# A change to a kernel

A Trainium2 kernel in raw Bass. Each change is traced through the code before it is run; then its result is given, and at the end why.

## The inputs

The reference program's inputs, by name, type and shape:

~~~text
x: float32 [16, 256, 256]
ctx_2048: float32 [16, 256, 512]
mask_BxS2_if0: int32 [16, 256]
mask_BxS2_fk1: float32 [16, 256]
g_xattn: float32 [2]
g_ffn: float32 [2]
L0_xattn_W_in: float32 [256, 256]
L0_xattn_b_in: float32 [256]
L0_xattn_g_res: float32 [256]
L0_xattn_g_init: float32 [512]
L0_ffn_cn_w1: float32 [256, 256]
L0_ffn_cn_b1: float32 [256]
L0_ffn_cn_w2: float32 [256, 128]
L0_ffn_cn_b2: float32 [128]
L0_ffn_cn_w3: float32 [128, 64]
L0_ffn_cn_b3: float32 [64]
L0_ffn_cn_w4: float32 [64, 1]
L0_ffn_cn_b4: float32 [1]
L0_ffn_gc_w1: float32 [256, 128]
L0_ffn_gc_b1: float32 [128]
L0_ffn_gc_w2: float32 [128, 64]
L0_ffn_gc_b2: float32 [64]
L0_ffn_gc_w3: float32 [64, 1]
L0_ffn_gc_b3: float32 [1]
L0_ffn_adaptive_range: float32 [1]
L1_xattn_W_src: float32 [512, 512]
L1_xattn_b_src: float32 [512]
L1_xattn_W_tgt: float32 [256, 256]
L1_xattn_b_tgt: float32 [256]
L1_xattn_W_out: float32 [256, 512]
L1_xattn_b_out: float32 [256]
L1_ffn_U1: float32 [256, 64]
L1_ffn_V1: float32 [64, 1024]
L1_ffn_b1: float32 [1024]
L1_ffn_U2: float32 [1024, 64]
L1_ffn_V2: float32 [64, 256]
L1_ffn_b2: float32 [256]
~~~

## The kernel

This version passes the check below. Parts that the changes do not touch are left out, as marked.

~~~python
import math
from contextlib import ExitStack
import numpy as np
import concourse.bass as bass
from concourse import mybir
F32 = mybir.dt.float32
F32R = mybir.dt.float32r
I32 = mybir.dt.int32
BF16 = mybir.dt.bfloat16
ALU = mybir.AluOpType
ACT = mybir.ActivationFunctionType
AXIS = mybir.AxisListType
P = 128
B, S, D, DC = 16, 256, 256, 512
TILES = B * S // P
TS = S // P
DK = D // P
FK = DC // P
GROUP = 512
GT = GROUP // P
HALF = GROUP // 2
NG = B * S // GROUP
HEADS, HD = 8, 32
QH = 4
# ... lines 25 to 45 left out
SCALE = 1.0 / math.sqrt(HD)
PARTS = 4
# ... lines 48 to 60 stand in the diff
    return 0 <= p < PAIRS and p % PAIR_ROUND < 2
def leaves(p):
# ... lines 63 to 78 left out
def need(eng, sem, count):
    if isinstance(count, int) and count <= 0:
        return
    eng.wait_ge(sem, count)
def need_alone(eng, sem, count, passed):
    if isinstance(count, int):
        return need(eng, sem, count)
    eng.wait_ge(sem, count)
    eng.sem_inc(passed, 1)
# ... lines 88 to 95 left out
def over_batches(eng, body):
    for b in range(HEAD):
        body(b, b % 2)
    with eng.Fori(HEAD // 2, B // 2 - 1) as i:
        body(2 * i, 0)
        body(2 * i + 1, 1)
    for b in range(B - 2, B):
# ... lines 103 to 110 stand in the diff
    return isinstance(b, int) and b == n - 1
def is_at(b, n):
    return isinstance(b, int) and b == n
def is_first(b):
    return isinstance(b, int) and b == 0
def build(nc, x, ctx_in, lens, mask, g_xattn, g_ffn, w_in, b_in, g_res, g_init,
# ... lines 117 to 122 left out
    with ExitStack() as whole:
        def sb(name, shape, dt=F32, stack=whole):
            return stack.enter_context(nc.sbuf_tensor(name, shape, dt))
        def sem(name):
            return whole.enter_context(nc.semaphore(name))
        banks = whole.enter_context(nc.psum_tensor("bank", [P, 8, 512], F32))
        bank = [banks[:, i, :] for i in range(8)]
# ... lines 130 to 132 left out
        ident = sb("ident", [P, P])
# ... lines 134 to 150 left out
        bk_col = sb("bk_col", [P, DK])
        bq_col = sb("bq_col", [P, DK])
# ... lines 153 to 239 left out
        with ExitStack() as st:
            sb("raw_first", [P, 74 * KB // 4], F32, st)
            wsrc_raw = sb("wsrc_raw", [P, FK, DC], F32, st)
            wtgt_raw = sb("wtgt_raw", [P, DK, D], F32, st)
# ... lines 244 to 255 stand in the diff
            c_xnTq = sb("c_xnTq", [P, DK, S], F32, st)
            c_kT = sb("c_kT", [P, DK, S], F32, st)
            c_qT = sb("c_qT", [P, DK, S], F32, st)
# ... lines 259 to 267 stand in the diff
            d_xn = [sb(f"d_xn{s}", [P, GT, D], F32, st) for s in range(2)]
            d_pT = [sb("d_pT0", [P, GROUP], F32R, st)]
            sb("c_last", [P, 72 * KB // 4], F32, st)
# ... lines 271 to 286 left out
        s_passed = sem("waits_passed")
# ... lines 288 to 302 left out
        b_back, b_x2 = sem("b_result_in_psum"), sem("b_x_updated")
# ... lines 304 to 306 left out
        c_xn_ok, c_ctxT_ps, c_ctxT_ok, c_xnT_ps, c_xnTq_ok, c_xnT_ok = (sem("c_" + n) for n in (
            "xn_ready", "ctxT_in_psum", "ctxT_copied", "xnT_in_psum", "xnTq_copied", "xnT_copied"))
        c_k_ps, c_k_ok, c_q_ps, c_q_ok, c_v_ps, c_vraw, c_v_ok = (sem("c_" + n) for n in (
# ... lines 310 to 320 stand in the diff
        s_v1, d_phi = sem("v1_parts_ready"), sem("d_lowrank_high_ready")
        d_xn_ok, d_xT_ps, d_xT_ok, d_p_ps, d_p_ok, d_h_ps, d_h_ok = (sem("d_" + n) for n in (
# ... lines 323 to 326 left out
            "bias_added", "stored"))
        def column(v):
# ... lines 329 to 334 stand in the diff
            (gres_row[:], g_res.rearrange("(c p) -> c p", p=P)),
            (win_raw[:], w_in.rearrange("(c p) e -> p c e", p=P)),
# ... lines 337 to 346 stand in the diff
        ]
        loads_b = [
# ... lines 349 to 367 left out
        weight_turns = ([(wsrc_raw, o, f, wsrcT) for f in range(FK) for o in range(FK)]
                        + [(wtgt_raw, o, f, wtgtT) for f in range(DK) for o in range(DK)]
                        + [(wout_raw, o, f, woutT) for f in range(2 * DK) for o in range(DK)])
        WT_BANKS = len(weight_turns) // 4
        WT_AT = {7: range(0, 2), 8: range(2, 4), 9: range(4, WT_BANKS)}
# ... lines 373 to 382 stand in the diff
            sp.dma_start(lens_i[:], lens).then_inc(s_lens, 16)
            def weights_in(loads, done):
                for dst, src in loads:
                    sp.dma_start(dst, src, allow_slow_non_contiguous=True).then_inc(done, 16)
            def x_in(i, first, last):
                sp.dma_start(x_sb[:, TS * first:TS * last, :].rearrange("p (b k) d -> p b k d", k=TS),
                             x_dram[first:last].rearrange("b p k d -> p b k d")).then_inc(s_x_in[i], 16)
            def stream_a(b):
                need(sp, a_u_ok, b - CTXS + 1)
                need(sp, a_ssqd, b - CTXS + 1)
                sp.dma_start(a_ctx[b % CTXS][:], ctx_dram[b]).then_inc(a_ctx_in[b % CTXS], 16)
# ... lines 394 to 409 left out
            sp.wait_ge(a_out_ps, 10)
            weights_in(loads_c, s_wc)
            weights_in(loads_d, s_wd)
            sp.wait_ge(a_out_ps, B)
# ... lines 414 to 443 stand in the diff
                             .rearrange("p (c k) d -> p c k d", k=TS)).then_inc(d_stored, 16)
            def store_half(n, half):
                sp.wait_ge(d_y_ok, 2 * n + half + 1)
                sp.dma_start(out_dram[n][:, half:half + 1], x_sb[:, GT * n + TS * half:GT * n + TS * (half + 1), :]
# ... lines 448 to 452 left out
            sp.wait_ge(d_stored, 16 * (NG + 1))
        @block.gpsimd
        def _(pool):
            nc.gpsimd.memset(ident[:], 0.0).then_inc(s_zero, 1)
# ... lines 457 to 480 left out
            def next_stats(b, s, tiles, mv, tmp, nstat, npre, nnext, count):
                need_alone(pool, nstat, count, s_passed)
                nc.gpsimd.tensor_scalar(tmp[:], mv[:, :, 1], LN_EPS, None, ALU.add).then_inc(npre, 1)
                nc.gpsimd.tensor_copy(mu[:, bass.ds(tiles * b, tiles)], mv[:, :, 0]).then_inc(nnext, 1)
                need(pool, npre, count)
                nc.gpsimd.tensor_tensor(rstd[:, bass.ds(tiles * b, tiles)], tmp[:],
                                        neg_half[:, 0:tiles], ALU.pow).then_inc(nnext, 1)
            def scales_a(b):
# ... lines 489 to 496 left out
                nc.gpsimd.tensor_scalar(a_tmp[r][:, TS:2 * TS], a_ssq[r][:], 1.0 / DC, RMS_EPS,
                                        ALU.mult, ALU.add).then_inc(a_pre, 1)
# ... lines 499 to 501 left out
                nc.gpsimd.tensor_tensor(a_off[r][:], a_neg[r][:], a_scl[r][:, 0:TS], ALU.mult).then_inc(a_scale, 1)
# ... lines 503 to 510 left out
            def bias_a(b):
                pool.wait_ge(a_xs_ok, b + 1)
                xb = x_sb[:, TS * b:TS * (b + 1), :]
                nc.gpsimd.tensor_tensor(xb, xb, bin_b[:].unsqueeze(1).to_broadcast([P, TS, D]),
                                        ALU.add).then_inc(a_xb, 1)
# ... lines 516 to 545 left out
            def bias_c(b):
                need(pool, c_xn_ok, b + 1)
                xb = x_sb[:, bass.ds(TS * b, TS), :]
                nc.gpsimd.tensor_tensor(xb, xb, bout_b[:].unsqueeze(1).to_broadcast([P, TS, D]),
                                        ALU.add).then_inc(c_xb, 1)
            def split_k(b):
                need_alone(pool, c_k_ok, b + 1, s_passed)
                need_alone(pool, c_stack_in, 16 * STACK_DMAS * b, s_passed)
                nc.gpsimd.tensor_copy(c_parts[:, K_HI, :, :], c_kT[:]).then_inc(c_k_split, 1)
                need(pool, c_k_split, 2 * b + 1)
                nc.gpsimd.tensor_tensor(c_parts[:, K_LO, :, :], c_kT[:], c_parts[:, K_HI, :, :].bitcast(F32),
                                        ALU.subtract).then_inc(c_k_split, 1)
            def split_q(b):
                need(pool, c_qhi_ok, b + 1)
                nc.gpsimd.tensor_tensor(c_parts[:, Q_LO, :, :], c_qT[:], c_parts[:, Q_HI, :, :].bitcast(F32),
# ... lines 561 to 567 stand in the diff
                    split_q(b + 1)
# ... lines 569 to 577 left out
            def split_v1():
                pool.wait_ge(s_wd, 16 * len(loads_d))
                pool.wait_ge(b_x2, NG)
                nc.gpsimd.tensor_copy(v1_hi[:], v1_sb[:]).then_inc(s_v1, 1)
                pool.wait_ge(s_v1, 1)
                nc.gpsimd.tensor_tensor(v1_lo[:], v1_sb[:], v1_hi[:].bitcast(F32), ALU.subtract).then_inc(s_v1, 1)
# ... lines 584 to 589 left out
            pool.wait_ge(c_k_split, 4)
# ... lines 591 to 593 left out
            def bias_d(n, s):
                need(pool, d_xn_ok, n + 1)
                xb = x_sb[:, bass.ds(GT * n, GT), :]
                nc.gpsimd.tensor_tensor(xb, xb, b2_b[:].unsqueeze(1).to_broadcast([P, GT, D]),
                                        ALU.add).then_inc(d_xb, 1)
            over_pairs(pool, NG, bias_d)
        @block.scalar
        def _(act):
            def weights_turned(slot):
                for t in WT_AT.get(slot, ()):
                    raw, _, f, turned = weight_turns[4 * t]
                    act.wait_ge(s_wT_ps, t + 1)
                    rows = 512 // turned.shape[2]
                    nc.scalar.activation(turned[:, f:f + rows, :],
                                         bank[6 + t % 2][:].rearrange("p (f o) -> p f o", f=rows), ACT.Copy,
                                         scale=SCALE if raw is wtgt_raw else 1.0).then_inc(s_wT, 1)
# ... lines 610 to 654 left out
            def layer4_b(p, u):
                act.wait_ge(b_ps[3], 2 * p + u + 1)
                need(act, b_upd, 2 * (p - 1) + u + 1)
                nc.scalar.activation(b_tt[u][:], bank[u][:], ACT.Tanh, bias=cb4[:], scale=0.5).then_inc(b_ok[3], 1)
# ... lines 659 to 695 left out
            nc.scalar.copy(gres_col[:], bank[7][:, 4:4 + DK]).then_inc(s_gate, 1)
            act.wait_ge(s_gate, 2)
            for c in range(DK):
                op = nc.scalar.activation(winT[:, c, :], bank[5][:, c * D:(c + 1) * D], ACT.Copy,
                                          scale=gres_col[:, c:c + 1])
# ... lines 701 to 783 left out
            def high_q(b):
                need(act, c_q_ok, b + 1)
                need(act, c_stack_in, 16 * STACK_DMAS * b)
                nc.scalar.copy(c_parts[:, Q_HI, :, :], c_qT[:]).then_inc(c_qhi_ok, 1)
            def xnTq_c(b, src=5):
                need(act, c_xnT_ps, b + 1)
                need(act, c_q_ps, b)
                need(act, c_xnT_ok, b)
                nc.scalar.copy(c_xnTq[:].rearrange("p c t -> p (c t)"), bank[src][:]).then_inc(c_xnTq_ok, 1)
            def xnT_c(b, s):
# ... lines 794 to 814 stand in the diff
                nc.scalar.copy(c_upT[s][:, hg, :], bank[6][:, hg * S:(hg + 1) * S]).then_inc(c_up_ok, 1)
            def v_c(b, s):
                need(act, c_vraw, b + 1)
                need(act, c_up_ps, 2 * (b - 1))
                for k in range(TS):
                    op = nc.scalar.activation(c_v[s][:, k, :], c_vb[:, k, :], ACT.Copy,
                                              scale=mask_col[:, bass.ds(b, 1), k])
                op.then_inc(c_v_ok, 1)
            def xnT_d(n, c):
                need(act, d_xT_ps, 2 * n + 2 - c)
# ... lines 825 to 840 stand in the diff
                before_last = is_at(b, B - 2)
# ... lines 842 to 866 stand in the diff
                    xnT_d(0, 1)
                    xnT_d(0, 0)
                update_c(b, s, 0)
# ... lines 870 to 878 left out
            high_q(0)
            xnT_c(0, 0)
            slot_b(PAIRS)
            ctxT_c(1, 1, 1)
# ... lines 883 to 890 stand in the diff
                m = 4 * n + j
# ... lines 892 to 908 left out
        def _(pe):
            mm = nc.tensor.matmul
# ... lines 911 to 997 left out
            def layer4_b(p):
                pe.wait_ge(b_ok[2], p + 1)
                need(pe, b_ok[0], 4 * min(p + 1, PAIRS - 1) + 2)
                for u in range(2):
                    rows = slice(u * D // 4, (u + 1) * D // 4)
                    mm(bank[u][:], cw4[rows, :], b_h3[rows, :], start=True, stop=True).then_inc(b_ps[3], 1)
# ... lines 1004 to 1177 left out
            def xnT_c(b, s, dst=5):
                need(pe, c_xn_ok, b + 1)
                need(pe, c_ctxT_ok, 2 * b + 1)
                for c in range(DK):
                    for k in range(TS):
                        op = nc.tensor.transpose(bank[dst][:, c * S + k * P:c * S + (k + 1) * P],
                                                 c_xn[s][:, k, c * P:(c + 1) * P], ident[:])
                op.then_inc(c_xnT_ps, 1)
            def v_c(b, s, k):
                if k == 0:
                    need(pe, c_k_ok, b + 1)
                for f in range(FK):
                    op = mm(bank[4][:, k * D:(k + 1) * D], c_ctxT[s][:, f, k * P:(k + 1) * P],
                            wsrcT[:, f, D:2 * D], start=f == 0, stop=f == FK - 1)
                if k == TS - 1:
                    op.then_inc(c_v_ps, 1)
            def q_c(b, s, dst=5):
                need(pe, c_xnTq_ok, b + 1)
                for m in range(DK):
                    for c in range(DK):
                        op = mm(bank[dst][:, m * S:(m + 1) * S], wtgtT[:, c, m * P:(m + 1) * P],
# ... lines 1199 to 1240 stand in the diff
                    for j in range(QH):
                        h = QH * hg + j
                        op = mm(bank[6][j * HD:(j + 1) * HD, hg * S:(hg + 1) * S],
                                c_v[s][:, q, h * HD:(h + 1) * HD], c_pT[hg][:, j, q * S:(q + 1) * S],
                                start=q == 0, stop=q == TS - 1)
                op.then_inc(c_up_ps, 1)
# ... lines 1247 to 1250 left out
            def out_begin(b, s):
                need(pe, c_xnT_ok, b + 1)
                need(pe, c_x3, b)
                for f in range(DK):
                    out_part(s, 0, f)
            def out_c(b, s):
# ... lines 1257 to 1260 left out
                op.then_inc(c_out_ps, 1)
            def xnT_d(n, c):
                need(pe, d_xn_ok, n + 1)
                if c == 0:
                    pe.wait_ge(c_vraw, B)
                    need(pe, d_p_ok, n)
                else:
                    pe.wait_ge(c_q_ok, B)
                    need(pe, d_xT_ok, 2 * n - 1)
                    need(pe, d_y_ok, 2 * (n - LEAD - 1))
                for k in range(GT):
                    op = nc.tensor.transpose(bank[4 + c][:, k * P:(k + 1) * P],
                                             d_xn[n % 2][:, k, c * P:(c + 1) * P], ident[:])
                op.then_inc(d_xT_ps, 1)
            def lowrank_d(n):
                if n == 0:
                    pe.wait_ge(s_wd, 16 * len(loads_d))
                need(pe, d_xT_ok, 2 * n + 2)
                for c in range(DK):
                    for half in range(2):
                        op = mm(bank[4][half * RANK:(half + 1) * RANK, 0:HALF], u1_sb[:, c, :],
                                d_xnT[n % 2][:, c, half * HALF:(half + 1) * HALF], start=c == 0, stop=c == DK - 1)
# ... lines 1283 to 1299 stand in the diff
                if last:
# ... lines 1301 to 1323 stand in the diff
                if not first:
# ... lines 1325 to 1331 stand in the diff
                if is_at(b, B - 2):
                    xnT_d(0, 1)
                    xnT_d(0, 0)
                update_c(b, s, 0)
# ... lines 1336 to 1349 left out
            pe.wait_ge(b_x2, NG - 2)
            ctxT_c(1, 1, 1)
            ctxT_c(1, 1, 0)
            back_b(NG - 2)
            k_c(1, 1)
            xnT_c(1, 1)
# ... lines 1356 to 1364 stand in the diff
                for e in range(2):
                    mm(bank[2 * (j % 2) + e][:], v1_hi[:, 2 * j + e, :], d_pT[n % LEAD][:], start=True, stop=False)
                    op = mm(bank[2 * (j % 2) + e][:], v1_lo[:, 2 * j + e, :], d_pT[n % LEAD][:],
# ... lines 1368 to 1378 left out
            def out_d(n, s):
                if n == 0:
                    pe.wait_ge(c_x3, B)
# ... lines 1382 to 1389 left out
            def body_d(n):
# ... lines 1391 to 1400 left out
                if n + LEAD < NG:
                    lowrank_d(n + LEAD)
                if n > 0:
                    out_d(n - 1, 1 - n % 2)
# ... lines 1405 to 1413 stand in the diff
            out_d(NG - 1, 1)
        @block.vector
        def _(dve):
# ... lines 1417 to 1423 left out
            v.tensor_tensor_scan(bound[:], ones_row[:], lens_f[:], -1.0, ALU.mult, ALU.add).then_inc(s_bchain, 1)
            dve.wait_ge(s_bchain, 3)
            v.tensor_scalar(wrap[:], bound[:], 0.0, float(S), ALU.is_lt, ALU.mult).then_inc(s_vconst, 1)
            dve.wait_ge(s_vconst, 2)
            v.tensor_tensor(bound[:], bound[:], wrap[:], ALU.add).then_inc(s_bchain, 1)
# ... lines 1429 to 1492 left out
            def rows(t, count):
# ... lines 1494 to 1502 left out
            def constants_b():
                dve.wait_ge(s_wb, 16 * len(loads_b))
                v.tensor_copy(cw4[:], cw4_col[:].to_broadcast([P, P])).then_inc(s_vconst, 1)
                v.tensor_copy(gw3[:], gw3_col[:].to_broadcast([D // 4, P])).then_inc(s_vconst, 1)
                v.tensor_scalar(cb4[:], cb4[:], 0.5, None, ALU.mult).then_inc(s_vconst, 1)
                v.tensor_scalar(gb3[:], gb3[:], 0.5, None, ALU.mult).then_inc(s_vconst, 1)
                v.tensor_scalar(k_tt[:], arange[:], sgn[:], 0.3, ALU.mult, ALU.mult).then_inc(s_vconst, 1)
                v.tensor_scalar(k_gt[:], arange[:], sgn[:], 0.7, ALU.mult, ALU.mult)
                v.tensor_scalar(k_one[:], sgn[:], 0.1, None, ALU.mult).then_inc(s_vconst, 1)
                dve.wait_ge(s_vconst, 8)
            def constants_c():
                dve.wait_ge(s_wc, 16 * len(loads_c))
                v.tensor_scalar(neg_row[:], neg_row[:], 0.0, MASKED, ALU.is_equal, ALU.mult).then_inc(s_neg, 1)
                v.tensor_scalar(bq_col[:], bq_col[:], SCALE, None, ALU.mult).then_inc(s_scaled, 1)
                v.tensor_scalar(bout_b[:], bout_b[:], gates[:, 2:3], None, ALU.mult).then_inc(s_scaled, 1)
                v.tensor_scalar(b2_b[:], b2_b[:], gates[:, 3:4], None, ALU.mult).then_inc(s_scaled, 1)
                dve.wait_ge(s_scaled, 5)
            def offset_b(p):
# ... lines 1521 to 1525 left out
                v.tensor_scalar(b_kb[:, four], b_gt[:, four], k_gt[:], k_one[:], ALU.mult, ALU.add).then_inc(b_kbok, 1)
                dve.wait_ge(b_kbok, entered_before(p) + 1)
            def update_b(p, u):
# ... lines 1529 to 1539 left out
                v.tensor_tensor(b_o[lane][:, 1, :], b_o[lane][:, 1, :], b_t1[u][:], ALU.subtract).then_inc(b_upd, 1)
            def x_b(n):
# ... lines 1542 to 1545 left out
                op.then_inc(b_x2, 1)
            def stats_b(n):
                g = n % 2
                dve.wait_ge(b_x2, n + 1)
# ... lines 1550 to 1560 left out
            v.tensor_tensor_scan(patch[:], ones_row[:], bank[1][0:B, 0:S], -1.0, ALU.mult, ALU.add).then_inc(s_bchain, 1)
# ... lines 1562 to 1569 left out
            v.tensor_scalar(ginit_b[:], ginit_b[:], math.exp(LOGP), None, ALU.mult).then_inc(s_scaled, 1)
            v.tensor_scalar(bin_b[:], bin_b[:], gates[:, 0:1], None, ALU.mult).then_inc(s_scaled, 1)
# ... lines 1572 to 1644 left out
            def biased(dst, src_bank, col, b, ps, ok, used, use_count):
                need(dve, ps, b + 1)
                need(dve, used, use_count)
                for m in range(DK):
                    op = v.scalar_tensor_tensor(dst[:, m, :], src_bank[:, m * S:(m + 1) * S], col[:, m:m + 1],
                                                mask_b[:, bass.ds(b, 1), :].rearrange("p o t -> p (o t)"),
                                                ALU.add, ALU.mult)
                op.then_inc(ok, 1)
            def v_c(b, src=4):
                need(dve, c_v_ps, b + 1)
# ... lines 1655 to 1683 stand in the diff
                xb = x_sb[:, bass.ds(TS * b, TS), :].rearrange("p k d -> p (k d)")
                v.scalar_tensor_tensor(xb, bank[7][:], gates[:, 2:3], xb, ALU.mult, ALU.add).then_inc(c_x3, 1)
                next_moments(b, s, c_nbn, c_nstat, c_next, c_x3)
# ... lines 1687 to 1694 left out
            def lowrank_d(n):
                need(dve, d_p_ps, n + 1)
                need(dve, d_h_ps, 4 * (n - LEAD + 1))
                parts = [slice(half * RANK, (half + 1) * RANK) for half in range(2)]
                tokens = [slice(half * HALF, (half + 1) * HALF) for half in range(2)]
                pT = d_pT[n % LEAD]
                for half in range(2):
                    op = v.tensor_copy(pT[parts[half], tokens[half]], bank[4][parts[half], 0:HALF])
                op.then_inc(d_phi, 1)
                need(dve, d_phi, n + 1)
                for half in range(2):
                    op = v.tensor_tensor(pT[parts[1 - half], tokens[half]], bank[4][parts[half], 0:HALF],
# ... lines 1707 to 1766 stand in the diff
                    biased(c_kT, bank[4], bk_col, b + 2, c_k_ps, c_k_ok, c_k_split, 2 * (b + 2))
# ... lines 1768 to 1777 left out
            biased(c_qT, bank[7], bq_col, 0, c_q_ps, c_q_ok, c_qlo_ok, 0)
            biased(c_kT, bank[6], bk_col, 0, c_k_ps, c_k_ok, c_k_split, 0)
            slot_b(PAIRS)
# ... lines 1781 to 1789 stand in the diff
                need(dve, d_q_ps, 4 * n + 4)
# ... lines 1791 to 1831 left out
~~~

## The check

Each version is built for the chip and then run in the instruction-level simulator with its race detector on. The run must end, and the outputs must be finite and agree with the reference within bounds. A version can fail by a data race, a semaphore race, a deadlock, NaN or inf, wrong values, a read of memory that it has not written, or a refusal by the build. The simulator fills memory that was never written with NaN and refuses most reads of bytes that still belong to an earlier tile.

## Change 1, to the kernel above

~~~diff
--- before.py
+++ after.py
@@ -48,13 +48,13 @@
 Q_LO, Q_HI, K_HI, K_LO = range(PARTS)
 GCOL = 8
 MASK_ROW = 3 * HD
-STACK_DMAS = 3 * QH + 1
+STACK_DMAS = 7
+SHIFTS = 2
 LEAD = 2
 HEAD = 6
 KB = 1024
 MASKED = -1e30
 OUT_BANK = (7, 5)
-ASIDE = 2 * B - 3
 def group_of(p, u):
     return NG // 2 * (p // PAIR_ROUND) + 2 * (p % 2) + u
 def enters(p):
@@ -103,8 +103,6 @@
         body(b, b % 2)
 def enters_late(b):
     return NG // 2 + b - 1 if isinstance(b, int) and 1 <= b <= NG // 2 else None
-def turned_bank(n, j):
-    return (5, 7)[j % 2] if isinstance(n, int) and n == ASIDE else j
 def beyond(b, n):
     return isinstance(b, int) and b >= n
 def is_last(b, n):
@@ -244,12 +242,20 @@
             wout_raw = sb("wout_raw", [P, DK, 2 * D], F32, st)
         with ExitStack() as st:
             sb("c_first", [P, 4 * KB + KB // 2], F32, st)
-            c_p = [sb(f"c_p{h}", [P, TS, QH, S], F32, st) for h in range(2)]
+            c_junk = sb("c_junk", [P, TS, QH, S], BF16, st)
+            c_nmx = [sb(f"c_nmx{h}", [P, TS, QH], F32, st) for h in range(2)]
+            c_sum = [sb(f"c_sum{h}", [P, TS, QH], F32, st) for h in range(2)]
+            c_ln = [sb(f"c_ln{h}", [P, TS, QH], F32, st) for h in range(2)]
+            c_inv = [sb(f"c_inv{h}", [P, TS, QH], F32, st) for h in range(2)]
+            c_fix = [sb(f"c_fix{h}", [P, TS, QH], F32, st) for h in range(2)]
+            c_shift = [sb(f"c_shift{h}", [P, TS, SHIFTS, QH], F32R, st) for h in range(2)]
+            c_rows = [sb(f"c_rows{h}", [SHIFTS * QH, S], F32R, st) for h in range(2)]
+            sb("c_second", [P, 9 * KB // 4 + 3 * KB // 8 - 16], F32, st)
             c_pT = [sb(f"c_pT{h}", [P, QH, TS * S], F32, st) for h in range(2)]
             c_xnT = [sb(f"c_xnT{s}", [P, DK, S], F32, st) for s in range(2)]
             c_upT = [sb(f"c_upT{s}", [P, DK, S], F32, st) for s in range(2)]
-            c_stack = [None, sb("c_stack1", [MASK_ROW + 1, 2, QH, DK, S], F32R, st)]
-            c_stack[0] = sb("c_stack0", [MASK_ROW + 1, 2, QH, DK, S], F32R, st)
+            c_stack = [None, sb("c_stack1", [MASK_ROW + 1 + SHIFTS, 2, QH, DK, S], F32R, st)]
+            c_stack[0] = sb("c_stack0", [MASK_ROW + 1 + SHIFTS, 2, QH, DK, S], F32R, st)
             c_ctx = [sb(f"c_ctx{s}", [P, TS, DC], F32, st) for s in range(2)]
             c_ctxT = [sb(f"c_ctxT{s}", [P, FK, S], F32, st) for s in range(2)]
             c_xn = [sb(f"c_xn{s}", [P, TS, D], F32, st) for s in range(2)]
@@ -259,9 +265,6 @@
             c_parts = sb("c_parts", [P, PARTS, DK, S], F32R, st)
             c_v = [sb(f"c_v{s}", [P, TS, D], F32, st) for s in range(2)]
             c_vb = sb("c_vb", [P, TS, D], F32, st)
-            c_nmx = [sb(f"c_nmx{h}", [P, TS, QH], F32, st) for h in range(2)]
-            c_sum = [sb(f"c_sum{h}", [P, TS, QH], F32, st) for h in range(2)]
-            c_inv = [sb(f"c_inv{h}", [P, TS, QH], F32, st) for h in range(2)]
         with ExitStack() as st:
             v1_hi = sb("v1_hi", [P, F // P, P], F32R, st)
             v1_lo = sb("v1_lo", [P, F // P, P], F32R, st)
@@ -310,11 +313,13 @@
             "kT_in_psum", "kT_ready", "qT_in_psum", "qT_ready", "v_in_psum", "v_biased", "v_ready"))
         c_k_split, c_qhi_ok, c_qlo_ok, c_stack_in = (sem("c_" + n) for n in (
             "k_parts_ready", "q_high_ready", "q_low_ready", "stacks_in"))
-        c_s_ps, c_mx_ok, c_p_ok, c_inv_ok, c_pn_ok = (sem("c_" + n) for n in (
-            "scores_in_psum", "max_ready", "probs_ready", "inverse_sums_ready", "probs_normalised"))
+        c_s_ps, c_mx_ok, c_sum_ok, c_ln_ok, c_inv_ok = (sem("c_" + n) for n in (
+            "scores_in_psum", "max_ready", "sums_ready", "log_sums_ready", "inverse_sums_ready"))
+        c_fixed, c_shift_hi, c_shift_ok, c_rows_ps, c_rows_ok, c_rows_in = (sem("c_" + n) for n in (
+            "shift_chain", "shift_high_ready", "shift_parts_ready", "shift_rows_in_psum", "shift_rows_ready", "shift_rows_in"))
         s_neg, s_ones = sem("mask_rows_ready"), sem("stack_ones_ready")
-        c_pT_ps, c_pT_act, c_pT_dve, c_up_ps, c_up_ok, c_out_ps, c_xb, c_x3 = (sem("c_" + n) for n in (
-            "probsT_in_psum", "even_probsT_copied", "odd_probsT_copied", "update_in_psum",
+        c_sT_ps, c_pT_ok, c_up_ps, c_up_ok, c_out_ps, c_xb, c_x3 = (sem("c_" + n) for n in (
+            "scoresT_in_psum", "probsT_ready", "update_in_psum",
             "update_copied", "out_in_psum", "bias_added", "x_updated"))
         c_nbn, c_nstat, c_npre, c_next = (sem("c_" + n) for n in (
             "next_bn", "next_moments", "next_chain", "next_stats_ready"))
@@ -329,6 +334,8 @@
             return v.rearrange("(c p) -> p c", p=P)
         def row_on_all(v):
             return v.partition_broadcast(P)
+        def heads_mixed(v):
+            return v.rearrange("(j d) o -> d j o", d=HD)
         loads_a = [
             (gates_row[:, 0:4:2], g_xattn.rearrange("(o c) -> o c", o=1)),
             (gates_row[:, 1:4:2], g_ffn.rearrange("(o c) -> o c", o=1)),
@@ -337,10 +344,14 @@
         ]
         rows_a = [(ginit_b[:], row_on_all(g_init[0:D])), (bin_b[:], row_on_all(b_in))]
         loads_c = [
-            (wsrc_raw[:], w_src.rearrange("(c p) f -> p c f", p=P)),
-            (wtgt_raw[:], w_tgt.rearrange("(c p) f -> p c f", p=P)),
+            *((wsrc_raw[:, c, :], heads_mixed(w_src[c * P:(c + 1) * P])) for c in range(DK)),
+            (wsrc_raw[:, DK:FK, :], w_src[D:2 * D].rearrange("(c p) f -> p c f", p=P)),
+            *((wtgt_raw[:, c, :], heads_mixed(w_tgt[c * P:(c + 1) * P])) for c in range(DK)),
             (wout_raw[:], w_out.rearrange("(c p) f -> p c f", p=P)),
-            (bk_col[:], column(b_src[0:D])), (bq_col[:], column(b_tgt)),
+            *((bk_col[:, c:c + 1], heads_mixed(b_src[c * P:(c + 1) * P].rearrange("(p o) -> p o", o=1)))
+              for c in range(DK)),
+            *((bq_col[:, c:c + 1], heads_mixed(b_tgt[c * P:(c + 1) * P].rearrange("(p o) -> p o", o=1)))
+              for c in range(DK)),
             (mask_b[:], mask.partition_broadcast(P)),
             (mask_col[:], mask.rearrange("b (k p) -> p b k", p=P)), (neg_row[:], mask),
             (bout_b[:], row_on_all(b_out)), (b2_b[:], row_on_all(b2)), (bv_b[:], row_on_all(b_src[D:2 * D])),
@@ -373,10 +384,6 @@
         assert WT_BANKS == 7
         def scores(tc):
             return banks[:, 2 * tc:2 * tc + 2, :].rearrange("p i (j t) -> p (i j) t", t=S)
-        def scores_free(eng, b, hg):
-            n = QH // 2 * (2 * b + hg)
-            need(eng, c_pT_act, n)
-            need(eng, c_pT_dve, n)
         block = whole.enter_context(nc.Block())
         @block.sync
         def _(sp):
@@ -414,30 +421,46 @@
             def stream_c(b, s):
                 need(sp, c_ctxT_ps, 2 * (b - 1))
                 sp.dma_start(c_ctx[s][:], ctx_dram[b]).then_inc(c_ctx_in[s], 16)
-            def stack_c(b, s):
-                if isinstance(b, int) and b == 1:
+            def sides_c(b, s, side, firsts):
+                for c, part in enumerate(firsts):
+                    sp.dma_start(
+                        c_stack[s][c * HD:(c + 1) * HD, side, :, :, :].rearrange("p j g t -> p j (g t)").bitcast(F32),
+                        c_parts[:, part, :, :].rearrange("p g t -> p (g t)").bitcast(F32)).then_inc(c_stack_in, 16)
+            def keys_c(b, s):
+                if b == 1:
                     sp.wait_ge(b_ok[3], 2 * PAIRS)
-                need_alone(sp, c_k_split, 2 * b + 2, s_passed)
-                need_alone(sp, c_qlo_ok, b + 1, s_passed)
-                need_alone(sp, c_s_ps, 2 * TS * (b - 1), s_passed)
-                for c, (first, step) in enumerate(((Q_HI, K_HI - Q_HI), (Q_LO, K_HI - Q_LO), (Q_HI, K_LO - Q_HI))):
-                    for j in range(QH):
-                        sp.dma_start(
-                            c_stack[s][c * HD:(c + 1) * HD, :, j, :, :].rearrange("p a g t -> p a (g t)").bitcast(F32),
-                            c_parts[j * HD:(j + 1) * HD, first:first + step + 1:step, :, :]
-                            .rearrange("p a g t -> p a (g t)").bitcast(F32)).then_inc(c_stack_in, 16)
+                need(sp, c_k_split, 2 * b + 2)
+                need(sp, c_sT_ps, 2 * TS * (b - 1))
+                sides_c(b, s, 1, (K_HI, K_HI, K_LO))
+            def queries_c(b, s):
+                need(sp, c_qlo_ok, b + 1)
+                sides_c(b, s, 0, (Q_HI, Q_LO, Q_HI))
+                if b < 2:
+                    sp.wait_ge(s_ones, b + 1)
                 sp.dma_start(
                     c_stack[s][MASK_ROW:MASK_ROW + 1, 1, :, :, :].rearrange("p j g t -> p (j g) t").bitcast(F32),
                     neg_row[b:b + 1, :].unsqueeze(1).to_broadcast([1, QH * DK, S])).then_inc(c_stack_in, 16)
-            def body_stack(b, s):
-                stack_c(b, s)
-                if not beyond(b + 2, B):
-                    stream_c(b + 2, s)
+            def rows_c(b, s, hg):
+                sp.wait_ge(c_rows_ok, 2 * b + hg + 1)
+                sp.dma_start(c_stack[s][MASK_ROW + 1:MASK_ROW + 1 + SHIFTS, 0, :, hg, :].bitcast(F32),
+                             c_rows[hg][:].bitcast(F32)).then_inc(c_rows_in, 16)
             stream_c(0, 0)
             stream_c(1, 1)
             sp.wait_ge(s_neg, 1)
+            keys_c(0, 0)
+            queries_c(0, 0)
+            stream_c(2, 0)
             for b in range(B):
-                body_stack(b, b % 2)
+                if b > 0:
+                    rows_c(b - 1, 1 - b % 2, 1)
+                if b + 1 < B:
+                    keys_c(b + 1, 1 - b % 2)
+                rows_c(b, b % 2, 0)
+                if b + 1 < B:
+                    queries_c(b + 1, 1 - b % 2)
+                if b + 3 < B:
+                    stream_c(b + 3, 1 - b % 2)
+            rows_c(B - 1, 1, 1)
             def store(n, s):
                 need(sp, d_y_ok, 2 * (n + 1))
                 sp.dma_start(out_dram[n], x_sb[:, bass.ds(GT * n, GT), :]
@@ -561,7 +584,8 @@
                                         ALU.subtract).then_inc(c_qlo_ok, 1)
             def ones_c(s, before, count):
                 pool.wait_ge(before, count)
-                nc.gpsimd.memset(c_stack[s][MASK_ROW:MASK_ROW + 1, 0, :, :, :].bitcast(F32), 1.0).then_inc(s_ones, 1)
+                nc.gpsimd.memset(c_stack[s][MASK_ROW:MASK_ROW + 1 + SHIFTS, :, :, :, :].bitcast(F32), 1.0)\
+                    .then_inc(s_ones, 1)
                 pool.wait_ge(s_ones, s + 1)
             def body_c(b, s):
                 if not is_last(b, B):
@@ -794,21 +818,31 @@
                 need(act, c_xnTq_ok, b + 1)
                 need(act, c_out_ps, b - 1)
                 nc.scalar.copy(c_xnT[s][:], c_xnTq[:]).then_inc(c_xnT_ok, 1)
-            def exps_c(b, hg, tc):
+            def sums_c(b, hg, tc):
                 n = 2 * b + hg
                 need(act, c_mx_ok, TS * n + tc + 1)
-                need(act, c_pT_ps, QH * (n - 1))
+                need(act, c_shift_ok, n - 1)
                 for j in range(QH):
-                    op = nc.scalar.activation(c_p[hg][:, tc, j, :], scores(tc)[:, j, :], ACT.Exp,
+                    op = nc.scalar.activation(c_junk[:, tc, j, :], scores(tc)[:, j, :], ACT.Exp,
                                               bias=c_nmx[hg][:, tc, j:j + 1],
                                               accum_out=c_sum[hg][:, tc, j:j + 1])
-                op.then_inc(c_p_ok, 1)
-            def probsT_c(b, hg, heads=range(0, QH, 2)):
+                op.then_inc(c_sum_ok, 1)
+            def logs_c(b, hg):
                 n = 2 * b + hg
-                for j in heads:
-                    need(act, c_pT_ps, QH * n + j + 1)
-                    need(act, c_up_ps, n - 1)
-                    nc.scalar.copy(c_pT[hg][:, j, :], bank[turned_bank(n, j)][:]).then_inc(c_pT_act, 1)
+                need(act, c_sum_ok, TS * (n + 1))
+                nc.scalar.activation(c_ln[hg][:], c_sum[hg][:], ACT.Ln).then_inc(c_ln_ok, 1)
+                need(act, c_ln_ok, n + 1)
+                nc.scalar.activation(c_inv[hg][:], c_ln[hg][:], ACT.Exp, scale=-1.0).then_inc(c_inv_ok, 1)
+            def rows_c(b, hg):
+                n = 2 * b + hg
+                need(act, c_rows_ps, n + 1)
+                need(act, c_rows_in, 16 * (n - 1))
+                nc.scalar.copy(c_rows[hg][:], bank[6][0:SHIFTS * QH, hg * S:(hg + 1) * S]).then_inc(c_rows_ok, 1)
+            def probsT_c(b, hg, q):
+                n = 2 * b + hg
+                need(act, c_sT_ps, TS * n + q + 1)
+                need(act, c_up_ps, n - 1)
+                nc.scalar.activation(c_pT[hg][:, :, q * S:(q + 1) * S], scores(q), ACT.Exp).then_inc(c_pT_ok, 1)
             def update_c(b, s, hg):
                 need(act, c_up_ps, 2 * b + hg + 1)
                 need(act, c_out_ps, b - 1)
@@ -825,16 +859,22 @@
                 need(act, d_p_ps, n - 1)
                 nc.scalar.copy(d_xnT[n % 2][:, c, :], bank[4 + c][:]).then_inc(d_xT_ok, 1)
             def last_c(b, s):
-                probsT_c(b - 1, 1, (0,))
-                exps_c(b, 0, 0)
-                probsT_c(b - 1, 1, (2,))
-                exps_c(b, 0, 1)
+                rows_c(b - 1, 1)
+                sums_c(b, 0, 0)
+                sums_c(b, 0, 1)
+                logs_c(b, 0)
+                probsT_c(b - 1, 1, 0)
+                probsT_c(b - 1, 1, 1)
+                xnT_d(1, 1)
                 update_c(b - 1, 1 - s, 1)
-                xnT_d(1, 1)
-                exps_c(b, 1, 0)
-                exps_c(b, 1, 1)
+                rows_c(b, 0)
+                sums_c(b, 1, 0)
+                sums_c(b, 1, 1)
+                logs_c(b, 1)
+                probsT_c(b, 0, 0)
+                probsT_c(b, 0, 1)
                 xnT_d(1, 0)
-                probsT_c(b, 0)
+                rows_c(b, 1)
                 update_c(b, s, 0)
             def body_c(b, s):
                 last, first, ahead = is_last(b, B), is_first(b), not beyond(b + 2, B)
@@ -842,25 +882,30 @@
                 if last:
                     last_c(b, s)
                     return
-                exps_c(b, 0, 0)
-                exps_c(b, 0, 1)
                 if not first:
-                    probsT_c(b - 1, 1)
-                if not last:
-                    high_q(b + 1)
+                    rows_c(b - 1, 1)
+                sums_c(b, 0, 0)
+                sums_c(b, 0, 1)
+                logs_c(b, 0)
+                if not first:
+                    probsT_c(b - 1, 1, 0)
+                high_q(b + 1)
+                if not first:
+                    probsT_c(b - 1, 1, 1)
                 if ahead:
                     ctxT_c(b + 2, s, 1)
                 if not first:
                     update_c(b - 1, 1 - s, 1)
-                if not last:
-                    v_c(b + 1, 1 - s)
+                rows_c(b, 0)
+                v_c(b + 1, 1 - s)
                 if ahead:
                     ctxT_c(b + 2, s, 0)
-                exps_c(b, 1, 0)
-                exps_c(b, 1, 1)
-                if not last:
-                    xnT_c(b + 1, 1 - s)
-                probsT_c(b, 0)
+                sums_c(b, 1, 0)
+                sums_c(b, 1, 1)
+                logs_c(b, 1)
+                probsT_c(b, 0, 0)
+                probsT_c(b, 0, 1)
+                xnT_c(b + 1, 1 - s)
                 if ahead:
                     xnTq_c(b + 2)
                 if before_last:
@@ -883,8 +928,10 @@
             ctxT_c(1, 1, 0)
             v_c(0, 0)
             xnTq_c(1)
+            nc.scalar.preload_act_table_set("natural_log_exp_and_others")
             over_batches(act, body_c)
-            probsT_c(B - 1, 1)
+            probsT_c(B - 1, 1, 0)
+            probsT_c(B - 1, 1, 1)
             update_c(B - 1, 1, 1)
             act.wait_ge(s_wd, 16 * len(loads_d))
             def hidden_d(n, j):
@@ -1199,42 +1246,45 @@
                                 c_xnTq[:, c, :], start=c == 0, stop=c == DK - 1)
                 op.then_inc(c_q_ps, 1)
             def scores_c(b, s, hg):
+                n = 2 * b + hg
                 need(pe, c_stack_in, 16 * STACK_DMAS * (b + 1))
                 if isinstance(b, int) and b < 2:
                     pe.wait_ge(s_ones, b + 1)
-                scores_free(pe, b, hg - 1)
-                need(pe, c_p_ok, TS * (2 * b + hg))
                 for tc in range(TS):
+                    need(pe, c_pT_ok, TS * (n - 2) + tc + 1)
+                    if isinstance(n, int) and n == 1:
+                        pe.wait_ge(c_sum_ok, tc + 1)
                     for j in range(QH):
-                        op = mm(scores(tc)[:, j, :], c_stack[s][:, 0, j, hg, tc * P:(tc + 1) * P],
-                                c_stack[s][:, 1, j, hg, :], start=True, stop=True)
+                        op = mm(scores(tc)[:, j, :], c_stack[s][0:MASK_ROW + 1, 0, j, hg, tc * P:(tc + 1) * P],
+                                c_stack[s][0:MASK_ROW + 1, 1, j, hg, :], start=True, stop=True)
                     op.then_inc(c_s_ps, 1)
-            def probsT_c(b, hg, heads=range(QH)):
+            def rows_c(b, hg):
                 n = 2 * b + hg
-                for j in heads:
-                    if j % 2 == 0:
-                        need(pe, c_pn_ok, 2 * n + j // 2 + 1)
-                        later = TS * (n + 1) + j // 2 + 1
-                        if not (isinstance(n, int) and n == ASIDE):
-                            need(pe, c_p_ok, min(later, TS * 2 * B) if isinstance(n, int) else later)
-                    if isinstance(n, int) and n == ASIDE:
-                        if j == 0:
-                            pe.wait_ge(c_q_ok, B)
-                            pe.wait_ge(d_xT_ok, 1)
-                        elif j == 1:
-                            pe.wait_ge(c_x3, b)
-                        else:
-                            pe.wait_ge((c_pT_act, c_pT_dve)[j % 2], QH // 2 * n + 1)
-                    for q in range(TS):
-                        for tc in range(TS):
-                            op = nc.tensor.transpose(
-                                bank[turned_bank(n, j)][:, q * S + tc * P:q * S + (tc + 1) * P],
-                                c_p[hg][:, tc, j, q * P:(q + 1) * P], ident[:])
-                    op.then_inc(c_pT_ps, 1)
+                need(pe, c_shift_ok, n + 1)
+                if isinstance(n, int) and n < 2:
+                    pe.wait_ge(b_x2, NG)
+                need(pe, c_up_ok, n - 1)
+                for tc in range(TS):
+                    op = nc.tensor.transpose(
+                        bank[6][0:SHIFTS * QH, hg * S + tc * P:hg * S + (tc + 1) * P],
+                        c_shift[hg][:, tc, :, :].rearrange("p a j -> p (a j)").bitcast(F32), ident[:])
+                op.then_inc(c_rows_ps, 1)
+            def scoresT_c(b, s, hg, q):
+                n = 2 * b + hg
+                need(pe, c_rows_in, 16 * (n + 1))
+                if is_last(b, B) and hg == 1:
+                    need(pe, c_pT_ok, TS * n + q + 1 - TS)
+                else:
+                    need(pe, c_sum_ok, TS * (n + 1) + q + 1)
+                rows = slice(0, MASK_ROW + 1 + SHIFTS)
+                for j in range(QH):
+                    op = mm(scores(q)[:, j, :], c_stack[s][rows, 1, j, hg, q * P:(q + 1) * P],
+                            c_stack[s][rows, 0, j, hg, :], start=True, stop=True)
+                op.then_inc(c_sT_ps, 1)
             def update_c(b, s, hg):
                 if is_first(b) and hg == 0:
                     pe.wait_ge(b_x2, NG)
-                scores_free(pe, b, hg + 1)
+                need(pe, c_pT_ok, TS * (2 * b + hg + 1))
                 need(pe, c_v_ok, b + 1)
                 need(pe, c_up_ok, 2 * b + hg)
                 for q in range(TS):
@@ -1283,17 +1333,21 @@
                 op.then_inc(d_p_ps, 1)
             def last_c(b, s):
                 scores_c(b, s, 0)
-                probsT_c(b - 1, 1, range(0, 2))
+                rows_c(b - 1, 1)
                 lowrank_d(0)
-                probsT_c(b - 1, 1, range(2, QH))
+                xnT_d(1, 1)
+                out_begin(b - 1, 1 - s)
+                scoresT_c(b - 1, 1 - s, 1, 0)
+                scoresT_c(b - 1, 1 - s, 1, 1)
+                rows_c(b, 0)
+                scores_c(b, s, 1)
                 update_c(b - 1, 1 - s, 1)
-                xnT_d(1, 1)
-                scores_c(b, s, 1)
-                out_begin(b - 1, 1 - s)
                 xnT_d(1, 0)
                 out_c(b - 1, 1 - s)
-                probsT_c(b, 0)
+                scoresT_c(b, s, 0, 0)
                 lowrank_d(1)
+                scoresT_c(b, s, 0, 1)
+                rows_c(b, 1)
                 update_c(b, s, 0)
             def body_c(b, s):
                 last, first, ahead = is_last(b, B), is_first(b), not beyond(b + 2, B)
@@ -1301,23 +1355,23 @@
                     last_c(b, s)
                     return
                 scores_c(b, s, 0)
-                if not last:
-                    q_c(b + 1, 1 - s)
-                    v_c(b + 1, 1 - s, 0)
+                if not first:
+                    rows_c(b - 1, 1)
+                q_c(b + 1, 1 - s)
+                v_c(b + 1, 1 - s, 0)
                 if first:
                     back_b(NG - 1)
                 if not first:
-                    probsT_c(b - 1, 1, range(0, 2))
+                    scoresT_c(b - 1, 1 - s, 1, 0)
                 if ahead:
                     ctxT_c(b + 2, s, 1)
                 if not first:
-                    probsT_c(b - 1, 1, range(2, QH))
-                if not first:
+                    scoresT_c(b - 1, 1 - s, 1, 1)
                     out_begin(b - 1, 1 - s)
-                if not last:
-                    v_c(b + 1, 1 - s, 1)
+                v_c(b + 1, 1 - s, 1)
                 if not first:
                     update_c(b - 1, 1 - s, 1)
+                rows_c(b, 0)
                 scores_c(b, s, 1)
                 if ahead:
                     ctxT_c(b + 2, s, 0)
@@ -1325,7 +1379,8 @@
                     out_c(b - 1, 1 - s)
                 if ahead:
                     k_c(b + 2, s, 4, range(0, 1))
-                probsT_c(b, 0)
+                scoresT_c(b, s, 0, 0)
+                scoresT_c(b, s, 0, 1)
                 if ahead:
                     k_c(b + 2, s, 4, range(1, DK))
                     xnT_c(b + 2, s)
@@ -1356,9 +1411,9 @@
             pe.wait_ge(c_vraw, 1)
             pe.wait_ge(b_ok[3], 2 * PAIRS)
             over_batches(pe, body_c)
-            probsT_c(B - 1, 1)
             out_begin(B - 1, 1)
-            update_c(B - 1, 1, 1)
+            scoresT_c(B - 1, 1, 1, 0)
+            scoresT_c(B - 1, 1, 1, 1)
             def hidden_d(n, j):
                 need(pe, d_p_ok, n + 1)
                 need(pe, d_h_ok, 4 * n + j - 1)
@@ -1405,9 +1460,11 @@
                 second_d(n, 2)
                 second_d(n, 3)
             pe.wait_ge(s_v1, 2)
-            scores_free(pe, B, 0)
+            pe.wait_ge(c_pT_ok, TS * (2 * B - 1) + 1)
             hidden_d(0, 0)
+            pe.wait_ge(c_pT_ok, TS * 2 * B)
             hidden_d(0, 1)
+            update_c(B - 1, 1, 1)
             out_c(B - 1, 1)
             for n in range(NG):
                 body_d(n)
@@ -1655,29 +1712,28 @@
                 need(dve, c_v_ok, b)
                 v.tensor_tensor(c_vb[:], bank[src][:].rearrange("p (k d) -> p k d", k=TS),
                                 bv_b[:].unsqueeze(1).to_broadcast([P, TS, D]), ALU.add).then_inc(c_vraw, 1)
-            def maxima_c(b, s, hg, tiles=range(TS)):
+            def maxima_c(b, s, hg):
                 n = 2 * b + hg
-                need(dve, c_p_ok, TS * (n - 1))
-                for tc in tiles:
+                need(dve, c_sum_ok, TS * (n - 1))
+                for tc in range(TS):
                     need_alone(dve, c_s_ps, TS * n + tc + 1, s_passed)
                     v.tensor_reduce(c_nmx[hg][:, tc, :], scores(tc), AXIS.X, ALU.max, negate=True)\
                         .then_inc(c_mx_ok, 1)
-            def inverse_c(b, hg):
-                need(dve, c_p_ok, TS * (2 * b + hg) + TS)
-                v.reciprocal(c_inv[hg][:], c_sum[hg][:]).then_inc(c_inv_ok, 1)
-            def normalise_c(b, hg, half):
+            def shift_c(b, hg):
                 n = 2 * b + hg
-                if half == 0:
-                    need(dve, c_inv_ok, n + 1)
-                js = slice(2 * half, 2 * half + 2)
-                pr = c_p[hg][:, :, js, :]
-                v.tensor_tensor(pr, pr, c_inv[hg][:, :, js].unsqueeze(3).to_broadcast([P, TS, 2, S]), ALU.mult)\
-                    .then_inc(c_pn_ok, 1)
-            def probsT_c(b, hg, j):
-                n = 2 * b + hg
-                need(dve, c_pT_ps, QH * n + j + 1)
-                need(dve, c_up_ps, n - 1)
-                v.tensor_copy(c_pT[hg][:, j, :], bank[turned_bank(n, j)][:]).then_inc(c_pT_dve, 1)
+                need(dve, c_inv_ok, n + 1)
+                v.tensor_tensor(c_fix[hg][:], c_inv[hg][:], c_sum[hg][:], ALU.mult).then_inc(c_fixed, 1)
+                need(dve, c_fixed, 3 * n + 1)
+                v.scalar_tensor_tensor(c_fix[hg][:], c_fix[hg][:], -1.0, c_ln[hg][:], ALU.add, ALU.add)\
+                    .then_inc(c_fixed, 1)
+                need(dve, c_fixed, 3 * n + 2)
+                v.tensor_tensor(c_fix[hg][:], c_nmx[hg][:], c_fix[hg][:], ALU.subtract).then_inc(c_fixed, 1)
+                need(dve, c_rows_ps, n - 1)
+                need(dve, c_fixed, 3 * n + 3)
+                v.tensor_copy(c_shift[hg][:, :, 0, :], c_fix[hg][:]).then_inc(c_shift_hi, 1)
+                need(dve, c_shift_hi, n + 1)
+                v.tensor_tensor(c_shift[hg][:, :, 1, :], c_fix[hg][:], c_shift[hg][:, :, 0, :].bitcast(F32),
+                                ALU.subtract).then_inc(c_shift_ok, 1)
             def finish_c(b, s):
                 need(dve, c_out_ps, b + 1)
                 need(dve, c_xb, b + 1)
@@ -1707,60 +1763,36 @@
                                          pT[parts[half], tokens[half]].bitcast(F32), ALU.subtract)
                 op.then_inc(d_p_ok, 1)
             def last_c(b, s):
-                maxima_c(b, s, 0, (0,))
-                probsT_c(b - 1, 1, 1)
-                maxima_c(b, s, 0, (1,))
-                probsT_c(b - 1, 1, 3)
+                maxima_c(b, s, 0)
                 lowrank_d(0)
+                shift_c(b, 0)
                 maxima_c(b, s, 1)
-                inverse_c(b, 0)
-                normalise_c(b, 0, 0)
-                normalise_c(b, 0, 1)
-                inverse_c(b, 1)
-                normalise_c(b, 1, 0)
-                probsT_c(b, 0, 1)
-                probsT_c(b, 0, 3)
-                normalise_c(b, 1, 1)
                 finish_c(b - 1, 1 - s)
+                shift_c(b, 1)
+                lowrank_d(1)
             def body_c(b, s):
                 last, first = is_last(b, B), is_first(b)
                 if last:
                     last_c(b, s)
                     return
                 maxima_c(b, s, 0)
-                if not last:
-                    biased(c_qT, bank[5], bq_col, b + 1, c_q_ps, c_q_ok, c_qlo_ok, b + 1)
+                biased(c_qT, bank[5], bq_col, b + 1, c_q_ps, c_q_ok, c_qlo_ok, b + 1)
                 if first:
                     x_b(NG - 1)
                 if not first and not beyond(b + 2, B):
                     xn_c(b + 2, s)
                 if is_at(b, B - 2):
                     xn_d(0)
-                if not first:
-                    probsT_c(b - 1, 1, 1)
-                inverse_c(b, 0)
-                normalise_c(b, 0, 0)
-                if first:
-                    v_c(b + 1)
-                    maxima_c(b, s, 1)
-                if not first:
-                    probsT_c(b - 1, 1, 3)
-                normalise_c(b, 0, 1)
-                if not first and not last:
-                    v_c(b + 1)
-                if not first:
-                    maxima_c(b, s, 1)
+                shift_c(b, 0)
+                v_c(b + 1)
+                maxima_c(b, s, 1)
                 if enters_late(b) is not None:
                     stats_b(enters_late(b))
                 if first:
                     xn_c(b + 2, s)
                 if not first:
                     finish_c(b - 1, 1 - s)
-                probsT_c(b, 0, 1)
-                inverse_c(b, 1)
-                normalise_c(b, 1, 0)
-                probsT_c(b, 0, 3)
-                normalise_c(b, 1, 1)
+                shift_c(b, 1)
                 if is_at(b, B - 2):
                     xn_d(1)
                 if not beyond(b + 2, B):
@@ -1781,9 +1813,6 @@
             x_b(NG - 2)
             biased(c_kT, bank[4], bk_col, 1, c_k_ps, c_k_ok, c_k_split, 2)
             over_batches(dve, body_c)
-            probsT_c(B - 1, 1, 1)
-            probsT_c(B - 1, 1, 3)
-            lowrank_d(1)
             xn_d(2)
             finish_c(B - 1, 1)
             def second_d(n, s):
~~~

### Trace

1. The diff in order.
- Constants: STACK_DMAS goes from 13 to 7, SHIFTS=2 is new, and ASIDE and `turned_bank` go.
- SBUF: c_p goes. c_junk, c_ln, c_fix, c_shift, c_rows and a pad come in, and the stacks grow from 97 to 99 partitions.
- Semaphores: c_sum_ok, c_ln_ok, c_fixed, c_shift_hi, c_shift_ok, c_rows_ps, c_rows_ok, c_rows_in, c_sT_ps and c_pT_ok replace the c_p, c_pn and c_pT ones.
- Loads: `heads_mixed` permutes the rows of w_src, w_tgt and both bias columns.
- SP: keys_c, queries_c and rows_c replace stack_c.
- Pool: the ones memset covers partitions 96..98, both sides.
- ACT: sums, logs, rows and probsT (exp of the transposed scores); new orders in last_c and body_c; a table preload.
- PE: rows_c (bank 6) and scoresT_c (banks 0-3); new orders; the tail update moves after hidden_d(0,1).
- DVE: shift_c replaces inverse, normalise and probsT; lowrank_d(1) moves into last_c.

2. Head layout. `"(j d) o -> d j o"` puts weight row j*32+d at partition 4d+j. `sides_c` reads 128 partitions and writes [32, 4, 512], so 4d+j lands at partition d, head j. The two orders agree. The bias columns use the same map. V columns D:2D and w_out are not permuted, and update_c still indexes `h * HD` over V. This closes.

3. Can increments of the next batch meet a c_stack_in wait? Keys give 3 and queries plus the mask row give 4, which is 7. keys_c(b+1) waits for c_k_split 2(b+1)+2. That comes from split_k(b+1), which first waits for `16 * STACK_DMAS * b` with its own b, here 112(b+1). The three key DMAs of b+1 therefore start only after all seven of b have landed. Closed.

4. Stack rows. The memset sets 96..98 to 1. The mask DMA rewrites side 1 of row 96 after `sp.wait_ge(s_ones, b + 1)`. rows_c fills side 0 of 97..98 from c_rows, row a*4+j, which matches `"p a j -> p (a j)"`. scoresT_c then gives K·Q + mask + shift. scores_c reads rows 0:97 only. The shift is nmx − (ln + inv·sum − 1), a corrected −max−ln(sum). The values close.

5. c_rows_in: can DMA n+1 fill the count for n? PE issues rows n+1 only after scoresT n, which waited for 16(n+1). For n=1, rows(0,1) and scoresT(0,1) come in body 1, before rows_c(1,0). One DMA is in flight at a time. Closed.

6. Stack reuse. keys_c(2) waits for c_sT_ps 4, which is all of batch 0. queries_c(2) follows on the same queue. Slot 0 is free. Closed.

7. SBUF. The new block is 4096 (junk) + 5·64 + 128 + 2048 + 10688 (pad of 2672 fp32) = 17280 bytes against 16384. The stacks move up by 896 bytes, and c_stack0 ends 896 bytes past the end of the 18 + 72 KiB at which the d tiles after c_last start. Which d tile lies there is in the left-out lines 271 to 286, so this stays undecided.

8. Bank 6. PE issues update_c(b-1,1), then rows_c(b,0) with n=2b, under `need(pe, c_up_ok, n - 1)`. For b=3 that is 5, so updates 0..4 are copied. Update 5, which has just been written, is not covered. ACT reads it from partitions 0..127, columns 256..511 of bank 6, while PE may write partitions 0..7, columns 0..255. The other wait, c_shift_ok 7, comes from logs_c(3,0), which stands before ACT's update_c(2,1), so it adds no cover. The bytes are disjoint, but the Trainium skill's PSUM page says two engines on one bank and quadrant at once collide even at disjoint columns. The older update_c guarded all earlier copies. A collision is possible here, depending on timing.

9. Middle trip, b=3, for a cycle. PE: scores(3,0), rows(2,1), q, v, scoresT(2,1,0), ctxT, scoresT(2,1,1), out_begin, v, update(2,1), rows(3,0), scores(3,1). ACT: rows(2,1), sums(3,0), logs, probsT(2,1,0), high_q, probsT(2,1,1), ctxT, update(2,1), rows(3,0), v, ctxT, sums(3,1). scoresT(2,1,0) needs c_sum_ok 2·6+1=13, the first tile of sums(3,0), which ACT reaches early. SP's rows(2,1) comes before keys(4), which needs c_sT_ps 12, fed by that row DMA. No cycle here.

10. Last batch, b=15. ACT last_c ends: probsT_c(15,0,0), probsT_c(15,0,1), xnT_d(1,0), rows_c(15,1), update_c(15,0). PE last_c has, before its last two calls: rows_c(15,0), scores_c(15,1), update_c(14,1), xnT_d(1,0), out_c(14), scoresT_c(15,0,0), lowrank_d(1), scoresT_c(15,0,1). Does lowrank_d(1) find its input? It has `need(pe, d_xT_ok, 2 * n + 2)`, which is 4 for n=1.

11. Count d_xT_ok. Each ACT xnT_d gives one increment. xnT_d(0,1) and xnT_d(0,0) in body B-2 give 2, and xnT_d(1,1) in last_c gives 3. The fourth is xnT_d(1,0), which ACT issues after `probsT_c(b, 0, 1)`.

12. probsT_c(15,0,1) has n=30, q=1 and waits for `TS * n + q + 1` = 62 on c_sT_ps. Batches 0..14 give 15·4 = 60, and scoresT_c(15,0,0) gives 61. The 62nd is scoresT_c(15,0,1), which PE issues only after lowrank_d(1) has passed its wait.

13. Can anything step around this? ACT's queue is strict FIFO, and the waits on PE stand in program order. PE's early pull covers LDWEIGHTS only and cannot pass a semaphore wait. No other engine increments c_sT_ps or d_xT_ok in the printed lines, and xnT_d(2,·) comes later. The old orders had ACT's xnT_d(1,0) before probsT_c(b,0), and PE's lowrank_d(1) after all of probsT_c(b,0), so the cycle is new. PE waits for d_xT_ok 4 with 3, and ACT waits for c_sT_ps 62 with 61, for ever.

14. Others that follow: DVE's lowrank_d(1) waits for d_p_ps 2, and SP's rows_c(15,1) waits for c_rows_ok 32. Neither can release PE or ACT. The tail after last_c (hidden_d(0,0), update, out_c) is never reached.

15. Weighing. The cycle in steps 10 to 13 holds on every schedule. The bank 6 overlap of step 8 comes earlier in the run but depends on timing and on how the detector treats disjoint columns. The overlap of step 7 rests on unseen lines. The forecast is a hang in the last batch, with the bank conflict as the second candidate.

Verdict before the run: it deadlocks (chance of passing: 3 in 100).

### Result

The version failed with a data race.

~~~text
PsumBankConflict: PSUM bank conflict (core 0): Activation READ(bank) and the earlier PE WRITE(bank) both use PSUM bank 6, partitions 0-31, and nothing orders them: the earlier instruction is PE instruction #740 and engine Activation is only synchronized with PE instructions through #730.
Prior Instruction I-3839 :  PE Matmult out=[dt.float32@bank_set+3456:[[4096, 8], [1, 128]]] in=[dt.float32@ident_set:[[128, 128], [1, 128]], dt.float32@c_shift1_set+8:[[16, 128], [1, 8]]] start_tensor_calc=True stop_tensor_calc=True is_transpose=True tile_size=(128, 32) tile_position=(0, 0)  update:S[c_shift_rows_in_psum]++1
Current Instruction I-1682 : ACT TensorCopy wait:S[c_update_in_psum]>=1 out=[dt.float32@c_upT0_set:[[512, 128], [1, 256]]] in=[dt.float32@bank_set+3072:[[4096, 128], [1, 256]]]  update:S[c_update_copied]++1
~~~

## Trying a fix

Step 8's short guard, at n=1: PE #740 is `rows_c(0, 1)`; ACT reads update 0 in bank 6. `rows_c` needs `c_up_ok` n, n-1 in the last batch. There, `update_c(15, 0)` needs `c_rows_ok` 32. Steps 10-13 need `xnT_d(1, 0)` earlier; step 7 needs 896 bytes less pad.

~~~diff
--- before.py
+++ after.py
@@ -251,5 +251,5 @@
             c_shift = [sb(f"c_shift{h}", [P, TS, SHIFTS, QH], F32R, st) for h in range(2)]
             c_rows = [sb(f"c_rows{h}", [SHIFTS * QH, S], F32R, st) for h in range(2)]
-            sb("c_second", [P, 9 * KB // 4 + 3 * KB // 8 - 16], F32, st)
+            sb("c_second", [P, 2 * KB + 3 * KB // 8 + 16], F32, st)
             c_pT = [sb(f"c_pT{h}", [P, QH, TS * S], F32, st) for h in range(2)]
             c_xnT = [sb(f"c_xnT{s}", [P, DK, S], F32, st) for s in range(2)]
@@ -873,6 +873,6 @@
                 logs_c(b, 1)
                 probsT_c(b, 0, 0)
+                xnT_d(1, 0)
                 probsT_c(b, 0, 1)
-                xnT_d(1, 0)
                 rows_c(b, 1)
                 update_c(b, s, 0)
@@ -1264,5 +1264,5 @@
                 if isinstance(n, int) and n < 2:
                     pe.wait_ge(b_x2, NG)
-                need(pe, c_up_ok, n - 1)
+                need(pe, c_up_ok, n - 1 if is_last(b, B) else n)
                 for tc in range(TS):
                     op = nc.tensor.transpose(
@@ -1349,4 +1349,5 @@
                 scoresT_c(b, s, 0, 1)
                 rows_c(b, 1)
+                pe.wait_ge(c_rows_ok, 2 * B)
                 update_c(b, s, 0)
             def body_c(b, s):
~~~

Every earlier update is now copied before PE writes shift rows. The last batch has issued only n-1 updates there, so its smaller count avoids a new cycle, and `c_rows_ok` 32 orders its final row read. The swap supplies `d_xT_ok` 4. The block totals 16384 bytes again, likely restoring the tested overlays. The remaining risk is the left-out code: another bank's guard, or a d tile that `lowrank_d(1)` now writes earlier. Chance of passing: 62 in 100.

The patched version passed the check.

The pass confirms that the conflict is gone and that the last batch ends; the patched version was not run on a chip. The patch cures the fault. On PE, `rows_c` now waits for ACT's copy of the preceding update, and update(15,0) for the last row copy. No run tested a hunk alone. The shorter pad rests on a guess at the left-out d tiles, so the overlay of step 7 is not proven.

## Why change 1 failed

The rule comes from the message and the Trainium skill's PSUM page: two engines may not be unordered on one bank and quadrant, even at disjoint columns. Before the change, `update_c` was the only writer of bank 6 that the printed lines show in the batch loop, and its own `need(pe, c_up_ok, 2 * b + hg)` covered every earlier copy.

A chip is exposed as well: the page reports error 1004 and mostly wrong reader data when the accesses overlap. Whether they would overlap in time was not run.

The trace in hindsight. Step 8 had the line and the skill rule, but tried only b=3, hg=0. The first trip with hg=1, n=1, drops the wait altogether, since `need` emits nothing for a count of 0. Step 15 then ranked it down because it "depends on timing". That was assumed: the check fails on accesses that "nothing orders", step 8 had already shown no order, and batch 0 precedes batch 15.

The cycle of steps 10 to 13 stands on the printed code. It was not run, since the race stops the check first. The patched version lacks it: ACT's `xnT_d(1, 0)` now precedes `probsT_c(b, 0, 1)`.

No step visited update(15,0) after rows(15,1). scoresT(15,0) requires only row DMA 31, so ACT's read of the last rows was unordered with that update's write. The patched version adds `pe.wait_ge(c_rows_ok, 2 * B)`.

To carry over. When a change gives a PSUM bank a second kind of writer, list for each write of either kind every earlier access to that bank and quadrant by another engine, whatever the columns. Check that a wait orders them, directly or through a chain of waits, on the first trip, on a middle trip and in a last trip whose order differs. An unordered pair in an early batch is met before a certain deadlock in the last.
